# A change to a kernel

A Trainium2 kernel in raw Bass. Each change is traced through the code before it is run; then its result is given, and at the end why.

## The inputs

From the reference program:

~~~python
kernel_name = 'mk_adaln_d2_jaxref_r4_72da56'
~~~

The reference program's inputs, by name, type and shape:

~~~text
L0_attn_x: float32 [8, 1024, 256]
L0_attn_ln_gamma: float32 [256]
L0_attn_ln_beta: float32 [256]
L0_attn_light_qkv_w: float32 [256, 1536]
L0_attn_light_out_w: float32 [512, 256]
L0_attn_q_route_tok: float32 [256]
L0_attn_kv_route_tok: float32 [256]
L0_attn_heavy_gamma: float32 [256]
L0_attn_heavy_q_w: float32 [256, 512]
L0_attn_heavy_kv_w: float32 [8, 128, 256]
L0_attn_heavy_null_kv: float32 [2, 8, 64]
L0_attn_heavy_out_w: float32 [512, 256]
L0_attn_null_q_token: float32 [256]
L0_ffn_Win: float32 [256, 64]
L0_ffn_bin_: float32 [64]
L0_ffn_W1: float32 [64, 16]
L0_ffn_b1: float32 [64, 16]
L0_ffn_W2: float32 [64, 16]
L0_ffn_b2: float32 [64]
L0_ffn_Wout: float32 [64, 256]
L0_ffn_bout: float32 [256]
L0_c: float32 [8, 256]
L0_wmod: float32 [256, 1536]
L1_attn_Wq: float32 [256, 256]
L1_attn_Wk: float32 [256, 256]
L1_attn_Wv: float32 [256, 256]
L1_attn_q_gamma: float32 [16]
L1_attn_q_beta: float32 [16]
L1_attn_k_gamma: float32 [16]
L1_attn_k_beta: float32 [16]
L1_attn_Wo: float32 [256, 256]
L1_attn_bo: float32 [256]
L1_ffn_w1: float32 [1024, 256]
L1_ffn_b1: float32 [1024]
L1_ffn_w2: float32 [256, 1024]
L1_ffn_b2: float32 [256]
L1_c: float32 [8, 256]
L1_wmod: float32 [256, 1536]
~~~

## The kernel

This version passes the check below. Parts that the changes do not touch are left out, as marked.

~~~python
from contextlib import ExitStack
import math
import numpy as np
import concourse.bass as bass
from concourse import mybir
F32 = mybir.dt.float32
BF16 = mybir.dt.bfloat16
I32 = mybir.dt.int32
U32 = mybir.dt.uint32
ALU = mybir.AluOpType
ACT = mybir.ActivationFunctionType
AX_X = mybir.AxisListType.X
P = 128
B, N, D = 8, 1024, 256
T = N // P
KD = D // P
H0, DH = 8, 64
HD = H0 * DH
WIN = 64
NPAD = N + 2 * WIN
NQ = 256
NITER, EPS, EPS0, DECAY = 20, 0.03, 4.0, 0.7
EFF_K = min(NQ * 9.0 / 8.0, N)
# ... lines 24 to 30 stand in the diff
ZONE_B = 13648
ARENA = 22864
MU, INNER = 64, 16
# ... lines 34 to 42 left out
def at(base, start, shape, dt=F32):
    n = int(np.prod(shape))
    v = base[:, start:start + (n if dt != BF16 else n // 2)]
    if dt != F32:
        v = v.bitcast(dt)
    names = " ".join(f"x{i}" for i in range(len(shape)))
    return v.rearrange(f"p ({names}) -> p {names}", **{f"x{i}": s for i, s in enumerate(shape)})
def zone(base, start):
    pos = [start]
    def view(shape, dt=F32):
        v = at(base, pos[0], shape, dt)
        pos[0] += int(np.prod(shape)) // (2 if dt == BF16 else 1)
        assert pos[0] <= ARENA
        return v
    return view
# ... lines 58 to 64 stand in the diff
def steps_of(key):
    return STEPS[key[0] if key[0] in STEPS else (key[0], key[2])]
def schedule():
# ... lines 68 to 78 left out
    order, done, credit, pace = [], {}, 0.0, 1.0
    lanes = [first, second]
    def turn(lane):
        key = lanes[lane][0]
# ... lines 83 to 89 stand in the diff
        if n + 1 == steps_of(key):
            lanes[lane].pop(0)
        return True
# ... lines 93 to 105 left out
def take(stages):
    live, left = {}, {}
    for key in ORDER:
        if key[0] not in stages:
            continue
        if key not in live:
            live[key], left[key] = stages[key[0]](key[1], key[2]), steps_of(key)
        next(live[key])
        left[key] -= 1
        if left[key] == 0:
            assert next(live[key], None) is None, key
# ... lines 117 to 124 left out
    return (n + 1) % 2 == 1
def qkv_counts(c):
    uses = qkv_uses(c)
# ... lines 128 to 140 stand in the diff
    def __call__(self, name):
        self.held.append(self.stack.enter_context(self.nc.semaphore(name)))
        return self.held[-1]
# ... lines 144 to 149 left out
def adaln_kernel(nc, a, out):
    ctx = ExitStack()
    with ctx:
        sem = Semaphores(nc)
        in_h, hn_stat, hn_var, hn_pow, hn_out = (sem(n) for n in ("in_h", "hn_stat", "hn_var", "hn_pow", "hn_out"))
        setup_sem, route_sem, pick_sem = Semaphores(nc), Semaphores(nc), Semaphores(nc)
        def sb(name, shape, dt=F32):
            return ctx.enter_context(nc.sbuf_tensor(name, shape, dt))
        def dram(name, shape, dt=F32):
            return nc.dram_tensor(name, shape, dt, kind="Internal").ap()
# ... lines 160 to 165 stand in the diff
        cmask = sb("cmask", [P, P], BF16)
        cols = sb("cols", [P, NCOLS])
        rows = sb("rows", [P, NROWS])
        modc = sb("modc", [P, 6 * KD, B])
        wqkv = sb("wqkv", [P, KD, 3 * HD])
        wlo = sb("wlo", [P, HD // P, D])
        whq = sb("whq", [P, KD, HD])
        whk = sb("whk", [P, KD, HD])
        whv = sb("whv", [P, KD, HD])
        who = sb("who", [P, HD // P, D])
        nullk = sb("nullk", [P, H0 // 2])
        nullv = sb("nullv", [1, H0, DH])
        win = sb("win", [P, KD, P])
        wfo = sb("wfo", [P, D])
        wqk1 = sb("wqk1", [P, KD, 2 * D])
        wv1 = sb("wv1", [P, KD, D])
        wo1 = sb("wo1", [P, KD, D])
        w1T = sb("w1T", [P, KD, F1])
# ... lines 184 to 191 left out
        xn = sb("xn", [P, T, D])
        hTf = sb("hTf", [P, KD * NPAD])
# ... lines 194 to 198 left out
        arena = sb("arena", [P, ARENA])
        pb2 = [ctx.enter_context(nc.psum_tensor(f"pb{i}", [P, 2, 512], F32)) for i in range(4)]
        bank = [pb2[i // 2][:, i % 2, :] for i in range(8)]
# ... lines 202 to 377 left out
        UB = 4
# ... lines 379 to 485 left out
        pmax, smax, na, cm, cmt, part, lns, cnt, ndef, flag = (col(i) for i in range(10))
        thr, cand, acc = (col(16 + i) for i in range(3))
        thri, candi, acci = thr.bitcast(I32), cand.bitcast(I32), acc.bitcast(I32)
        row, row8 = at(arena, 2048, [P])[0:1, :], at(arena, 2176, [2 * B])[0:1, :]
# ... lines 490 to 499 left out
        for _ in range(NITER):
# ... lines 501 to 723 left out
        pick_sem.close()
        x_in, out_done = ([sem(f"{n}{c}") for c in range(2)] for n in ("x_in", "out_done"))
# ... lines 726 to 731 stand in the diff
            sem(n) for n in ("t_s0", "v_soft", "a_exp0", "v_rec0", "p_norm0", "t_turn0", "a_pt", "v_pt", "t_pv0", "a_on", "t_o0", "v_o0", "p_o0"))
        v_hset, v_hss, v_hrn, p_hrn, v_hrg, t_hx, a_nT, t_hp, a_hqk, p_hrot, v_hr2, v_hrot, t_hqkT, a_hqkT, v_vh = (
            sem(n) for n in ("v_hset", "v_hss", "v_hrn", "p_hrn", "v_hrg", "t_hx", "a_nT", "t_hp", "a_hqk", "p_hrot", "v_hr2", "v_hrot",
                             "t_hqkT", "a_hqkT", "v_vh"))
        t_hs, v_hmx, a_hexp, v_hrc, p_hn, t_hturn, v_hpt, t_hpv, a_ho, t_ho, v_hout = (
            sem(n) for n in ("t_hs", "v_hmx", "a_hexp", "v_hrc", "p_hn", "t_hturn", "v_hpt", "t_hpv", "a_ho", "t_ho", "v_hout"))
        n_stat, n_var, n_pow, n_out, t_n2, a_n2, v_n2, p_bias, p_btmp = (
# ... lines 739 to 750 stand in the diff
        kt = view([H0 // 2, NH + 2 * WIN])
        vt = view([TH + 1, H0, DH])
        sm = [view([2, 2 * P]) for _ in range(2)]
        pm = [view([2, 2 * P]) for _ in range(3)]
        pt = [view([4, P]) for _ in range(2)]
        onT = view([H0 // 2, P])
# ... lines 757 to 770 stand in the diff
        vh = view([2, H0, DH])
        HB = ZONE_B + 4100
        view = zone(arena, HB)
# ... lines 774 to 777 left out
        view = zone(arena, HB)
        ph = [view([NQ + 4])[:, 0:NQ + 1] for _ in range(4)]
        pth = [view([3, P]) for _ in range(2)]
        otT, hout = view([H0 // 2, P]), view([2, D])
        ssum, rn, mxh, smh, rch = (small[:, o:o + n] for o, n in ((0, 4), (4, 4), (8, 16), (56, 4), (60, 4)))
# ... lines 783 to 791 stand in the diff
        xadd2 = [xh[:, KD * NH + i * D:KD * NH + (i + 1) * D] for i in range(2)]
        xpair = xh[:, KD * NH:KD * NH + 2 * D].rearrange("p (t d) -> p t d", d=D)
# ... lines 794 to 807 left out
        def score_no(b, c, g, kt_, h):
            return (att_base(b, c, g) + kt_) * G1 + h
# ... lines 810 to 815 left out
        def width(c, kt_):
            q0 = max(kt_ * P - c * NH, 0)
            return q0, NH - q0
        with nc.Block() as block:
            @block.tensor
            def _(t):
# ... lines 822 to 842 left out
                def light(b, c):
# ... lines 844 to 1027 left out
                def mlp0(b, c):
# ... lines 1029 to 1053 left out
                def proj(b, c):
# ... lines 1055 to 1058 left out
                    for i in range(TH):
# ... lines 1060 to 1064 left out
                        mm.then_inc(t_qk1, 1)
# ... lines 1066 to 1071 left out
                            mm = t.matmul(bank[bk][:, 0:D], hT2[:, k, i * P:(i + 1) * P], wv1[:, k, :], start=k == 0, stop=k == KD - 1)
                        mm.then_inc(t_v1, 1)
                        left[bk] = [(v_v1, TH * H + i + 1)]
# ... lines 1075 to 1100 stand in the diff
                                mm = t.matmul(bank[bk][:, i * P:(i + 1) * P], qh[:, i * P:(i + 1) * P], kh_[:, k0 + i * P:k0 + (i + 1) * P],
                                              start=False, stop=True, skip_group_check=True)
                        elif kind == "A":
                            t.matmul(bank[bk][:, 0:P], qh[:, P:2 * P], kh_[:, k0:k0 + P], start=True, stop=True)
                            mm = t.matmul(bank[bk][:, P:4 * P], qh[:, 3 * P:4 * P], kh_[:, k0:k0 + 3 * P], start=True, stop=True)
                        elif kind == "B":
                            mm = t.matmul(bank[bk][:, 0:2 * P], qh[:, 2 * P:3 * P], kh_[:, k0:k0 + 2 * P], start=True, stop=True)
                        else:
                            i = int(kind[1])
                            mm = t.matmul(bank[bk], qh[:, i * P:(i + 1) * P], kh_[:, 0:NH], start=True, stop=True)
# ... lines 1111 to 1135 stand in the diff
                        q0, w_ = width(c, kt_)
                        if kt_ == 0:
                            for w in left[3]:
                                t.wait_ge(*w)
                        for h in range(G1):
                            pr = h // 2
                            pn = pair_no(b, c, g, kt_, pr)
                            if h % 2 == 0:
                                if kt_ >= TH * c:
                                    t.wait_ge(p_tri, tri_no(b, c, g, kt_, pr) + 1)
                                else:
                                    t.wait_ge(a_exp1, 2 * pn + 2)
                            t.matmul(bank[3][32 * h:32 * h + HD1 + 1, q0:NH], v1[:, kt_, G1 * g + h, :], pp[pn % 4][:, h % 2, 0:w_],
                                     start=kt_ == 0, stop=kt_ >= TH * c, skip_group_check=True).then_inc(t_pv1, 1)
                        left[3] = [(a_og, (2 * b + c) * NG + g + 1)]
                    def normalize(g):
                        G = (2 * b + c) * NG + g
                        for w in left[7]:
                            t.wait_ge(*w)
                        t.wait_ge(a_og, G + 1)
                        for i in range(TH):
                            mm = t.transpose(bank[7][:, i * P:(i + 1) * P], og[G % 2][:, i * P:(i + 1) * P], ident[:, :])
# ... lines 1158 to 1170 stand in the diff
                    for g in range(NG):
                        steps = TH * (c + 1)
# ... lines 1173 to 1185 stand in the diff
                    times_v(*last)
                    yield
                    normalize(NG - 1)
                    yield
                    for k in range(KD):
                        for w in left[7]:
                            t.wait_ge(*w)
                        t.wait_ge(v_oc, (2 * b + c + 1) * NG)
# ... lines 1194 to 1208 left out
                def mlp1(b, c):
# ... lines 1210 to 1244 left out
            def _(v):
# ... lines 1246 to 1253 left out
                def light(b, c):
# ... lines 1255 to 1429 left out
                def mlp0(b, c):
# ... lines 1431 to 1458 left out
                def proj(b, c):
# ... lines 1460 to 1468 left out
                    for i in range(TH):
                        v.wait_ge(p_sq, TH * H + i + 1)
                        ins = v.tensor_reduce(hs[:, 2 * H1 * i:2 * H1 * (i + 1)], T1[:, i].rearrange("p (h d) -> p h d", d=HD1), AX_X, ALU.add)
# ... lines 1472 to 1477 left out
                    v.wait_ge(a_sq, H + 1)
                    v.reciprocal(hs, hs).then_inc(v_rs, 1)
                    for u in range(5):
                        if u < 4:
                            i, i0 = u // 2, 2 * (u % 2)
                            x4, a4 = (w[:, i0:i0 + 2, i * D:(i + 1) * D].rearrange("p t (h d) -> p t h d", d=HD1) for w in (QC, T1))
                            tb = tabA[:, i, TH * c + i0:TH * c + i0 + 2].unsqueeze(2).broadcast_to([P, 2, H1, HD1])
                            v.tensor_tensor(a4, x4, tb, ALU.mult).then_inc(v_ta, 1)
# ... lines 1486 to 1516 stand in the diff
                    def fill(g, kind, h):
                        G = (2 * b + c) * NG + g
# ... lines 1519 to 1525 stand in the diff
                        elif kind == "A":
                            v.tensor_reduce(m[:, h, 1, 1:2], bk[:, 0:P], AX_X, ALU.max)
                            ins = v.tensor_reduce(m[:, h, 3, 1:2], bk[:, P:4 * P], AX_X, ALU.max)
                        elif kind == "B":
                            ins = v.tensor_reduce(m[:, h, 2, 1:2], bk[:, 0:2 * P], AX_X, ALU.max)
                        else:
                            i = int(kind[1])
# ... lines 1533 to 1547 stand in the diff
                        rc = small[:, 16 * (G % 2):16 * (G % 2) + 16].rearrange("p (t h) -> p t h", h=G1)
                        v.wait_ge(t_og, G + 1)
                        v.reciprocal(rc, ov[:, :, :, HD1]).then_inc(v_rec1, 1)
                        v.wait_ge(v_rec1, G + 1)
                        if g == 0 and G:
                            v.wait_ge(p_o1, TH * (2 * b + c))
                        v.tensor_tensor(oc[:, :, g * G1 * HD1:(g + 1) * G1 * HD1].rearrange("p t (h d) -> p t h d", d=HD1),
# ... lines 1555 to 1574 stand in the diff
                    yield
                    normalize(NG - 1)
                    yield
                    for k in range(KD):
                        yield
                    for i in range(TH):
                        t_ = TH * (2 * b + c) + i
                        v.wait_ge(t_o1, t_ + 1)
# ... lines 1583 to 1586 left out
                def mlp1(b, c):
# ... lines 1588 to 1606 left out
            def _(s):
# ... lines 1608 to 1620 left out
                def light(b, c):
# ... lines 1622 to 1640 left out
                    def soften(n):
# ... lines 1642 to 1647 left out
                        for j in range(2):
                            ins = s.activation(pm[n % 3][:, j], sm[n % 2][:, j], ACT.Exp, bias=nmx[:, 2 * sl + j:2 * sl + j + 1], scale=-1.0,
# ... lines 1650 to 1673 left out
                def heavy(b, _):
                    yield
                    yield
                    for j in range(4):
                        if j % 2:
                            s.wait_ge(t_hx, 4 * b + j + 1)
                            for k in range(KD):
                                ins = s.activation(nT[:, j // 2, k], bank[5 + j // 2][:, k * NQ:(k + 1) * NQ], ACT.Copy, scale=cols[:, C_HG + k:C_HG + k + 1])
                            ins.then_inc(a_nT, 1)
                        yield
                    def turn_qk(j):
                        bv = bank[6].rearrange("p (c q) -> p c q", q=P)
                        q0 = (j % 2) * P
# ... lines 1687 to 1736 left out
                def mlp0(b, c):
# ... lines 1738 to 1754 left out
                def proj(b, c):
                    H = 2 * b + c
                    yield from norm_half("proj", b, c)
# ... lines 1758 to 1765 stand in the diff
                        yield
                    for _ in range(4):
                        yield
                    s.wait_ge(v_hs, H + 1)
                    s.activation(hs, hs, ACT.Sqrt).then_inc(a_sq, 1)
# ... lines 1771 to 1783 stand in the diff
                        n, pn = score_no(b, c, g, kt_, h), pair_no(b, c, g, kt_, h // 2)
                        q0, w_ = width(c, kt_)
                        s.wait_ge(t_s1, n + 1)
                        if h % 2 == 0 and pn >= 4:
                            s.wait_ge(t_pv1, 2 * (pn - 3))
                        s.activation(pp[pn % 4][:, h % 2, 0:w_], bank[n % 3][:, 0:w_], ACT.Exp).then_inc(a_exp1, 1)
                    def take_out(g):
                        G = (2 * b + c) * NG + g
                        s.wait_ge(t_pv1, score_no(b, c, g, TH * (c + 1) - 1, G1 - 1) + 1)
                        if G >= 2:
                            s.wait_ge(t_og, G - 1)
                        if g < 2:
                            s.wait_ge(t_o1, TH * (2 * b + c))
                        s.activation(og[G % 2], bank[3], ACT.Copy).then_inc(a_og, 1)
                    for _ in fills(c):
                        yield
                    yield
                    for g in range(NG):
                        steps = TH * (c + 1)
                        for kt_ in range(steps):
                            for h in range(G1):
                                score(g, kt_, h)
                            if g > 0 and kt_ == 0:
                                take_out(g - 1)
                            yield
                    take_out(NG - 1)
                    yield
                    yield
                    for k in range(KD):
                        s.wait_ge(t_oc, 2 * (2 * b + c) + k + 1)
                        s.wait_ge(t_og, (2 * b + c + 1) * NG)
                        s.activation(ocT[:, k], bank[7], ACT.Copy).then_inc(a_oc, 1)
                        yield
                    for i in range(TH):
                        yield
                def mlp1(b, c):
# ... lines 1820 to 1826 stand in the diff
                                     bias=cols[:, C_FB1 + m:C_FB1 + m + 1]).then_inc(a_g, 1)
                        yield
# ... lines 1829 to 1837 left out
            def _(g):
# ... lines 1839 to 1848 left out
                def light(b, c):
# ... lines 1850 to 1873 left out
                def heavy(b, _):
# ... lines 1875 to 1888 left out
                    for j in range(6):
                        yield
                        if j < 4:
                            x4, r = (w.rearrange("p (h d) -> p h d", d=DH) for w in (hqk[:, j], rt1))
# ... lines 1893 to 1932 left out
                def mlp0(b, c):
# ... lines 1934 to 1954 left out
                def proj(b, c):
# ... lines 1956 to 1958 left out
                    for i in range(TH):
                        g.wait_ge(a_qc, TH * H + i + 1)
# ... lines 1961 to 1998 stand in the diff
                    for gr in range(NG):
                        for kt_ in range(TH * (c + 1)):
                            if kt_ >= TH * c:
                                for pr in range(2):
                                    pn = pair_no(b, c, gr, kt_, pr)
                                    p2 = pp[pn % 4][:, :, 0:P]
                                    g.wait_ge(a_exp1, 2 * pn + 2)
                                    g.affine_select(out=p2, in_=p2, pattern=[[0, 2], [1, P]], compare_op=ALU.is_ge, fill=0.0, base=0,
                                                    channel_multiplier=-1).then_inc(p_tri, 1)
                            yield
                    yield
                    yield
                    for k in range(KD):
                        yield
                    for i in range(TH):
                        x = xt[:, TH * c + i]
                        g.wait_ge(v_o1, TH * (2 * b + c) + i + 1)
                        g.tensor_tensor(x, x, oc[:, i % 2], ALU.add).then_inc(p_o1, 1)
                        yield
                def mlp1(b, c):
# ... lines 2019 to 2038 left out
            def _(sp):
                def load_x(b, c):
# ... lines 2041 to 2046 stand in the diff
                        load_x(0, 1)
                        load_gates(0, 3, 4, gate3_in)
                    else:
                        sp.wait_ge(p_o1, 2 * TH * b)
                        sp.wait_ge(heavy_in, 16 * b)
                    load_gates(b, 0, 3, gates_in)
                    sp.dma_start(heavy_d.rearrange("(t p) d -> p t d", p=P), rows[:, R_NULL:R_NULL + D].unsqueeze(1).broadcast_to([P, T, D])).then_inc(fill_in, 16)
                    yield
                def heavy(b, _):
                    if b:
                        sp.wait_ge(p_w2, 2 * TH * b)
# ... lines 2058 to 2060 left out
                    for j in range(2):
                        sp.wait_ge(scattered[j], 16 * (b + 1))
                    sp.wait_ge(t_hT, 4 * (b + 1))
# ... lines 2064 to 2075 stand in the diff
                        yield
                    sp.wait_ge(p_w2, TH * (H + 1))
                    sp.dma_start(out[b:b + 1, c * NH:(c + 1) * NH].rearrange("o (t p) d -> p (o t) d", p=P), xt[:, TH * c:TH * c + TH, :]).then_inc(out_done[c], 16)
                    if b + 1 < B:
# ... lines 2080 to 2086 stand in the diff
        sem.close()
def kernel(**inputs):
    import concourse.bacc as bacc
# ... lines 2090 to 2096 left out
    arrays = {
# ... lines 2098 to 2110 left out
        "cols": np.concatenate([two(p("ln_gamma")), two(p("ln_beta")), two(p("heavy_gamma")),
                                np.tile(f("bin_"), 2)[:, None], pair(f("W1")), pair(f("b1")), pair(f("W2")),
# ... lines 2113 to 2147 left out
~~~

## The check

Each version is built for the chip and then run in the instruction-level simulator with its race detector on. The run must end, and the outputs must be finite and agree with the reference within bounds. A version can fail by a data race, a semaphore race, a deadlock, NaN or inf, wrong values, a read of memory that it has not written, or a refusal by the build. The simulator fills memory that was never written with NaN and refuses most reads of bytes that still belong to an earlier tile.

## Change 1, to the kernel above

~~~diff
--- before.py
+++ after.py
@@ -24,7 +24,8 @@
 H1, HD1 = 16, 16
 G1 = 4
 NG = H1 // G1
-HS = 2 * HD1
+KS = 6 * HD1
+KA = KS + 2
 F1 = 1024
 FT = F1 // P
 NH, TH = N // 2, T // 2
@@ -58,7 +59,7 @@
 STEPS = {
     "begin": 1, "start": 1, ("light", 0): 17 + 2 * (UNITS + 6), ("light", 1): 12 + 2 * (UNITS + 6),
     ("att", 0): 12 + 1 + 16 + 2 + 6, ("att", 1): 28 + 1 + 32 + 2 + 6,
-    "heavy": 61, ("mlp0", 0): 31, ("mlp0", 1): 23, ("proj", 0): 41, ("proj", 1): 41,
+    "heavy": 61, ("mlp0", 0): 31, ("mlp0", 1): 23, ("proj", 0): 37, ("proj", 1): 37,
     ("mlp1", 0): 25, ("mlp1", 1): 24, "hnorm": 10,
 }
 PACE = {("light", 0): 1.0, ("light", 1): 0.9, ("att", 0): 0.75, ("att", 1): 2.1}
@@ -83,7 +84,7 @@
         n = done.get(key, 0)
         if n == 0 and key in gate and done.get(gate[key], 0) < steps_of(gate[key]):
             return False
-        if key[0] == "proj" and key[2] == 0 and n == 33 and done.get(("light", key[1], 1), 0) < steps_of(("light", key[1], 1)):
+        if key[0] == "proj" and key[2] == 1 and n == 36 and done.get(("att", key[1], 0), 0) < 21:
             return False
         order.append(key)
         done[key] = n + 1
@@ -128,13 +129,26 @@
     return (sum(k == "q" or on_act(n) for n, (k, *_) in enumerate(uses)), sum(k == "q" or not on_act(n) for n, (k, *_) in enumerate(uses)))
 QKV_A, QKV_V = ([qkv_counts(c)[i] for c in range(2)] for i in range(2))
 QKV_T = [len(qkv_uses(c)) for c in range(2)]
+SLOT_LOADS = [sum((NG * c + g) % 3 == s for c in range(2) for g in range(NG)) for s in range(3)]
+def slot(c, g):
+    return (NG * c + g) % 3
+def group_loaded(b, c, g):
+    before = sum(slot(*divmod(i, NG)) == slot(c, g) for i in range(NG * c + g + 1))
+    return 64 * (SLOT_LOADS[slot(c, g)] * b + before)
 def att_base(b, c, g):
     return b * NG * 3 * TH + c * NG * TH + g * TH * (c + 1)
 def fills(c):
     kinds = ["D"] + ["F0", "F1", "F2", "F3"] * c + ["A", "B"]
-    return [(kind, h) for kind in kinds for h in (2, 3, 0, 1)]
+    return [(kind, h) for kind in kinds for h in range(G1)]
 def fill_base(b, c, g):
     return NG * (b * (len(fills(0)) + len(fills(1))) + (len(fills(0)) if c else 0)) + g * len(fills(c))
+def fills_beside(c, kt, h):
+    free = TH * (c + 1) - 2
+    if kt >= free:
+        return []
+    n, part = len(fills(c)), -(-len(fills(c)) // free)
+    mine = fills(c)[part * kt:min(part * kt + part, n)]
+    return [f for j, f in enumerate(mine) if j * G1 // part == h]
 class Semaphores:
     def __init__(self, nc):
         self.nc, self.stack, self.held = nc, ExitStack(), []
@@ -160,6 +174,8 @@
         mod_d = dram("mod_d", (B, 12 * D))
         h_d = dram("h_d", (B * N, D))
         heavy_d = dram("heavy_d", (N, D))
+        split_q = dram("split_q", (H1, 6, HD1, N), BF16)
+        split_k = dram("split_k", (H1, 3, HD1, N), BF16)
         ident = sb("ident", [P, P])
         identb = sb("identb", [P, P], BF16)
         wmask = sb("wmask", [P, 3, 2 * P])
@@ -726,6 +742,8 @@
         gates_in, gate3_in, fill_in, heavy_in = (sem(n) for n in ("gates_in", "gate3_in", "fill_in", "heavy_in"))
         g_in, rope_in = ([sem(f"{n}{j}") for j in range(4)] for n in ("g_in", "rope_in"))
         scattered = [sem(f"scattered{j}") for j in range(2)]
+        split_out = [[sem(f"split_out{c}{m}") for m in range(2)] for c in range(2)]
+        slot_in = [sem(f"slot_in{s}") for s in range(3)]
         t_hT, a_hT, v_hT, p_zero, t_qkv, a_qkv, v_qkv, p_halo = (
             sem(n) for n in ("t_hT", "a_hT", "v_hT", "p_zero", "t_qkv", "a_qkv", "v_qkv", "p_halo"))
         t_s0, v_soft, a_exp0, v_rec0, p_norm0, t_turn0, a_pt, v_pt, t_pv0, a_on, t_o0, v_o0, p_o0 = (
@@ -739,12 +757,13 @@
             sem(n) for n in ("n_stat", "n_var", "n_pow", "n_out", "t_n2", "a_n2", "v_n2", "p_bias", "p_btmp"))
         p_hv, v_hadd, t_win, a_s, a_rl, v_gt, t_wfo, v_xa, p_xa = (
             sem(n) for n in ("p_hv", "v_hadd", "t_win", "a_s", "a_rl", "v_gt", "t_wfo", "v_xa", "p_xa"))
-        t_qk1, a_qc, p_sq, t_v1, v_v1, v_hs, a_sq, v_rs, p_rot, p_pad, v_ta, v_r, t_sp, a_sp, v_sp = (
-            sem(n) for n in ("t_qk1", "a_qc", "p_sq", "t_v1", "v_v1", "v_hs", "a_sq", "v_rs", "p_rot", "p_pad", "v_ta", "v_r", "t_sp", "a_sp",
-                             "v_sp"))
-        p_clear, v_b3, t_mx, v_mx, v_ng, t_rt, v_rt, t_s1, a_exp1, p_tri, t_pv1, a_og, t_og, v_rec1, v_oc, t_oc, a_oc, t_o1, v_o1, p_o1 = (
-            sem(n) for n in ("p_clear", "v_b3", "t_mx", "v_mx", "v_ng", "t_rt", "v_rt", "t_s1", "a_exp1", "p_tri", "t_pv1", "a_og",
+        t_qk1, a_qc, p_sq, t_v1, v_v1, v_hs, a_sq, v_rs, p_rot, v_ta, v_r, t_sp, a_hi, v_rr, a_mi, p_lo = (
+            sem(n) for n in ("t_qk1", "a_qc", "p_sq", "t_v1", "v_v1", "v_hs", "a_sq", "v_rs", "p_rot", "v_ta", "v_r", "t_sp", "a_hi", "v_rr",
+                             "a_mi", "p_lo"))
+        p_one, v_b3, t_mx, v_mx, v_nm, v_nms, t_row, v_row, t_s1, a_exp1, p_tri, t_pv1, a_og, t_og, v_rec1, v_oc, t_oc, a_oc, t_o1, v_o1, p_o1 = (
+            sem(n) for n in ("p_one", "v_b3", "t_mx", "v_mx", "v_nm", "v_nms", "t_row", "v_row", "t_s1", "a_exp1", "p_tri", "t_pv1", "a_og",
                              "t_og", "v_rec1", "v_oc", "t_oc", "a_oc", "t_o1", "v_o1", "p_o1"))
+        row_in = [sem(f"row_in{j}") for j in range(2)]
         t_w1, a_g, a_gel, t_w2, v_w2, p_w2 = (sem(n) for n in ("t_w1", "a_g", "a_gel", "t_w2", "v_w2", "p_w2"))
         view = zone(arena, 0)
         qt = view([H0 // 2, 2, NH])
@@ -757,14 +776,16 @@
         xadd = view([D])
         nmx, sml, rcl = (small[:, o:o + 8] for o in (32, 40, 48))
         view = zone(arena, 0)
-        kT = view([NG, N])
-        qT = [view([NG, NH]), at(hTf, 0, [NG, NH])]
+        qa = [view([G1, NH], BF16) for _ in range(3)]
+        ka = [view([G1, N], BF16) for _ in range(2)] + [at(hTf, 0, [G1, N], BF16)]
         pp = [view([2, NH]) for _ in range(4)]
         ocT = view([KD, NH])
         og = [ocT[:, i] for i in range(2)]
         oc = view([TH, D])
-        nmT = [view([TH, P]) for _ in range(2)]
         nm = [view([G1, TH, 3]) for _ in range(2)]
+        nmf = [view([TH, G1]) for _ in range(2)]
+        nms = [view([TH, G1, 2], BF16) for _ in range(2)]
+        nmr = [view([NH], BF16) for _ in range(2)]
         view = zone(arena, ZONE_B)
         qz = view([H0 // 2, 2, NQ])
         kh = view([H0 // 2, NQ + 1])
@@ -783,9 +804,8 @@
         view = zone(arena, ZONE_B)
         sT, rl, gT = view([NH]), [view([NH]) for _ in range(2)], view([NH])
         view = zone(arena, ZONE_B)
-        QC, T1 = (view([TH, 2 * D]) for _ in range(2))
-        T2 = [view([2, D]) for _ in range(2)]
-        QKP = [view([TH, H1, HS]) for _ in range(2)]
+        QC, T1, T2 = (view([TH, 2 * D]) for _ in range(3))
+        parts = [view([4, NH], BF16) for _ in range(3)]
         hs = small[:, 512:512 + TH * 2 * H1]
         g1, xn2m = at(arena, ZONE_B, [FT, NH]), at(arena, ZONE_B + FT * NH, [TH, D])
         hT2 = xh[:, 0:KD * NH].rearrange("p (k n) -> p k n", k=KD)
@@ -1075,26 +1095,25 @@
                         yield
                     for _ in range(4 + 1 + 12):
                         yield
-                    t.wait_ge(p_pad, H + 1)
-                    for n in range(2 * NG):
-                        i2, g = divmod(n, NG)
+                    for n, m in enumerate((0, 2, 1, 3)):
                         bk = side_bank("proj", c)
                         for w in left[bk]:
                             t.wait_ge(*w)
-                        t.wait_ge(v_r, 4 * H + 2 * (i2 + 1))
+                        t.wait_ge(v_r, 4 * H + (2 if m < 2 else 4))
                         for i in range(TH):
-                            mm = t.transpose(bank[bk][:, i * P:(i + 1) * P], QKP[i2][:, i, g * G1:(g + 1) * G1, :].rearrange("p h d -> p (h d)"), ident[:, :])
+                            mm = t.transpose(bank[bk][:, i * P:(i + 1) * P], QC[:, i, m * P:(m + 1) * P], ident[:, :])
                         mm.then_inc(t_sp, 1)
-                        left[bk] = [(v_sp if n % 2 else a_sp, 4 * H + n // 2 + 1)]
+                        left[bk] = [(v_rr, 4 * H + n + 1)]
                         yield
                 def att(b, c):
                     mx = [fill_base(b, c, 0)]
                     k0 = c * NH
                     def fill(g, kind, h):
                         bk = 4 + mx[0] % 3
-                        qh, kh_ = qT[c][HS * h:HS * h + HD1, g], kT[HS * h:HS * h + HD1, g]
+                        qh, kh_ = qa[slot(c, g)][0:KS, h], ka[slot(c, g)][0:KS, h]
                         for w in left[bk]:
                             t.wait_ge(*w)
+                        t.wait_ge(slot_in[slot(c, g)], group_loaded(b, c, g))
                         if kind == "D":
                             t.matmul(bank[bk], identb[:, :], cmask[:, :].unsqueeze(1).broadcast_to([P, TH, P]), start=True, stop=True)
                             for i in range(TH):
@@ -1111,25 +1130,25 @@
                         mm.then_inc(t_mx, 1)
                         mx[0] += 1
                         left[bk] = [(v_mx, mx[0])]
-                    def add_max(g):
+                    def row_of(g):
                         G = (2 * b + c) * NG + g
                         for w in left[7]:
                             t.wait_ge(*w)
-                        t.matmul(bank[7], ident[:, :], qT[c][:, g], start=True, stop=True)
-                        t.wait_ge(v_ng, G + 1)
+                        t.wait_ge(v_nms, G + 1)
                         for i in range(TH):
-                            mm = t.matmul(bank[7][:, i * P:(i + 1) * P], nmT[g % 2][:, i], ident[:, :], start=False, stop=True, skip_group_check=True)
-                        mm.then_inc(t_rt, 1)
-                        left[7] = [(v_rt, G + 1)]
+                            mm = t.matmul(bank[7][0:2 * G1, i * P:(i + 1) * P], nms[g % 2][:, i].rearrange("p h s -> p (h s)"), identb[:, :], start=True, stop=True)
+                        mm.then_inc(t_row, 1)
+                        left[7] = [(v_row, G + 1)]
                     def score(g, kt_, h):
+                        G = (2 * b + c) * NG + g
                         n = score_no(b, c, g, kt_, h)
                         q0, w_ = width(c, kt_)
                         bk = n % 3
                         for w in left[bk]:
                             t.wait_ge(*w)
                         if kt_ == 0:
-                            t.wait_ge(v_rt, (2 * b + c) * NG + g + 1)
-                        t.matmul(bank[bk][:, 0:w_], kT[HS * h:HS * h + HD1 + 1, g, kt_ * P:(kt_ + 1) * P], qT[c][HS * h:HS * h + HD1 + 1, g, q0:NH],
+                            t.wait_ge(row_in[G % 2], 16 * (G // 2 + 1))
+                        t.matmul(bank[bk][:, 0:w_], ka[slot(c, g)][0:KA, h, kt_ * P:(kt_ + 1) * P], qa[slot(c, g)][0:KA, h, q0:NH],
                                  start=True, stop=True).then_inc(t_s1, 1)
                         left[bk] = [(a_exp1, n + 1)]
                     def times_v(g, kt_):
@@ -1158,13 +1177,12 @@
                         mm.then_inc(t_og, 1)
                         left[7] = [(v_oc, G + 1)]
                     if c == 0:
-                        left[3] = left[3] + [(v_b3, b + 1)]
-                    t.wait_ge(a_sp, 4 * (2 * b + c + 1))
-                    t.wait_ge(v_sp, 4 * (2 * b + c + 1))
+                        left[3] = left[3] + [(v_b3, 2 * b + 1)]
+                        t.wait_ge(p_one, 2 * (b + 1))
                     for kind, h in fills(c):
                         fill(0, kind, h)
                         yield
-                    add_max(0)
+                    row_of(0)
                     yield
                     t.wait_ge(v_v1, TH * (2 * b + c + 1))
                     last = None
@@ -1173,13 +1191,14 @@
                         for kt_ in range(steps):
                             for h in range(G1):
                                 score(g, kt_, h)
-                                if g + 1 < NG and kt_ < steps - 1:
-                                    fill(g + 1, *fills(c)[G1 * kt_ + h])
+                                if g + 1 < NG:
+                                    for f in fills_beside(c, kt_, h):
+                                        fill(g + 1, *f)
                                 if h == 1 and last is not None:
                                     times_v(*last)
                             last = (g, kt_)
-                            if g + 1 < NG and kt_ == steps - 1:
-                                add_max(g + 1)
+                            if g + 1 < NG and kt_ == steps - 2:
+                                row_of(g + 1)
                             if g > 0 and kt_ == 1:
                                 normalize(g - 1)
                             yield
@@ -1486,31 +1505,25 @@
                             yield
                         if u > 0:
                             i, i0 = (u - 1) // 2, 2 * ((u - 1) % 2)
-                            a3 = T1[:, i0:i0 + 2, i * D:(i + 1) * D]
-                            q4 = QKP[i][:, i0:i0 + 2, :, 0:HD1]
-                            a4 = a3.rearrange("p t (h d) -> p t h d", d=HD1)
+                            a3, b3 = (w[:, i0:i0 + 2, i * D:(i + 1) * D] for w in (T1, T2))
+                            q4, a4 = (w[:, i0:i0 + 2, i * D:(i + 1) * D].rearrange("p t (h d) -> p t h d", d=HD1) for w in (QC, T1))
                             rs4 = hs.rearrange("p (t h) -> p t h", t=TH)[:, i0:i0 + 2, i * H1:(i + 1) * H1].unsqueeze(3).broadcast_to([P, 2, H1, HD1])
                             tc4 = tabC[:, i, TH * c + i0:TH * c + i0 + 2].unsqueeze(2).broadcast_to([P, 2, H1, HD1])
                             chain0 = 12 * H + (min(u, 3) + 1 + 2 * (u - 1))
                             v.wait_ge(p_rot, 4 * H + u)
                             v.wait_ge(v_ta, chain0)
-                            v.tensor_tensor(a3, a3, T2[(u - 1) % 2], ALU.add).then_inc(v_ta, 1)
+                            v.tensor_tensor(a3, a3, b3, ALU.add).then_inc(v_ta, 1)
                             v.wait_ge(v_ta, chain0 + 1)
                             v.wait_ge(v_rs, 2 * H + 2)
                             v.tensor_tensor(a4, a4, rs4, ALU.mult).then_inc(v_ta, 1)
                             yield
                             v.wait_ge(v_ta, chain0 + 2)
-                            if H:
-                                v.wait_ge(t_sp, 2 * NG * H)
                             v.tensor_tensor(q4, a4, tc4, ALU.add).then_inc(v_r, 1)
                             yield
-                    for n in range(2 * NG):
-                        i2, g = divmod(n, NG)
+                    for n, m in enumerate((0, 2, 1, 3)):
                         bk = side_bank("proj", c)
-                        if n % 2:
-                            v.wait_ge(t_sp, 2 * NG * H + n + 1)
-                            v.wait_ge(p_o0, 2 * TH * (b + 1))
-                            v.tensor_copy(kT[:, g, c * NH:(c + 1) * NH] if i2 else qT[c][:, g], bank[bk]).then_inc(v_sp, 1)
+                        v.wait_ge(a_hi, 4 * H + n + 1)
+                        v.tensor_tensor(T1[:, m], bank[bk], parts[0][:, m], ALU.subtract).then_inc(v_rr, 1)
                         yield
                 def att(b, c):
                     mx = [fill_base(b, c, 0)]
@@ -1519,7 +1532,7 @@
                         bk = bank[4 + mx[0] % 3]
                         m = nm[g % 2]
                         if (kind, h) == fills(c)[0] and G >= 2:
-                            v.wait_ge(v_ng, G - 1)
+                            v.wait_ge(v_nm, 2 * G - 3)
                         v.wait_ge(t_mx, mx[0] + 1)
                         if kind == "D":
                             ins = v.tensor_reduce(m[:, h, :, 0], bk.rearrange("p (i k) -> p i k", k=P), AX_X, ALU.max)
@@ -1533,15 +1546,20 @@
                             ins = v.tensor_reduce(m[:, h, i, 2:3], bk, AX_X, ALU.max)
                         ins.then_inc(v_mx, 1)
                         mx[0] += 1
-                    def add_max(g):
+                    def row_of(g):
                         G = (2 * b + c) * NG + g
                         v.wait_ge(v_mx, mx[0])
                         if G >= 2:
-                            v.wait_ge(t_rt, G - 1)
-                        v.tensor_reduce(nmT[g % 2].rearrange("p i (h d) -> p h i d", d=HS)[:, :, :, HD1], nm[g % 2][:, :, :, 0:2 + c], AX_X, ALU.max,
-                                        negate=True).then_inc(v_ng, 1)
-                        v.wait_ge(t_rt, G + 1)
-                        v.tensor_copy(qT[c][:, g], bank[7]).then_inc(v_rt, 1)
+                            v.wait_ge(t_row, G - 1)
+                        v.tensor_reduce(nmf[g % 2], nm[g % 2][:, :, :, 0:2 + c].rearrange("p h i s -> p i h s"), AX_X, ALU.max, negate=True).then_inc(v_nm, 1)
+                        v.wait_ge(v_nm, 2 * G + 1)
+                        v.tensor_copy(nms[g % 2][:, :, :, 0], nmf[g % 2]).then_inc(v_nm, 1)
+                        v.wait_ge(v_nm, 2 * G + 2)
+                        v.tensor_tensor(nms[g % 2][:, :, :, 1], nmf[g % 2], nms[g % 2][:, :, :, 0], ALU.subtract).then_inc(v_nms, 1)
+                        v.wait_ge(t_row, G + 1)
+                        if G >= 2:
+                            v.wait_ge(row_in[G % 2], 16 * (G // 2))
+                        v.tensor_copy(nmr[g % 2][0:2 * G1, :], bank[7][0:2 * G1, :]).then_inc(v_row, 1)
                     def normalize(g):
                         G = (2 * b + c) * NG + g
                         ov = bank[7].rearrange("p (t h d) -> p t h d", h=G1, d=2 * HD1)
@@ -1555,20 +1573,25 @@
                                         ov[:, :, :, 0:HD1], rc.unsqueeze(3).broadcast_to([P, TH, G1, HD1]), ALU.mult).then_inc(v_oc, 1)
                     if c == 0:
                         v.memset(bank[3], 0.0).then_inc(v_b3, 1)
-                        v.wait_ge(p_clear, b + 1)
+                        v.wait_ge(p_o0, 2 * TH * (b + 1))
+                        for j in range(2):
+                            ins = v.memset(nm[j][:, :, 0, 1], -3e38)
+                        ins.then_inc(v_b3, 1)
                     for kind, h in fills(c):
                         fill(0, kind, h)
                         yield
-                    add_max(0)
+                    v.wait_ge(v_b3, 2 * (b + 1))
+                    row_of(0)
                     yield
                     for g in range(NG):
                         steps = TH * (c + 1)
                         for kt_ in range(steps):
-                            if g + 1 < NG and kt_ < steps - 1:
+                            if g + 1 < NG:
                                 for h in range(G1):
-                                    fill(g + 1, *fills(c)[G1 * kt_ + h])
-                            if g + 1 < NG and kt_ == steps - 1:
-                                add_max(g + 1)
+                                    for f in fills_beside(c, kt_, h):
+                                        fill(g + 1, *f)
+                                if kt_ == steps - 2:
+                                    row_of(g + 1)
                             if g > 0 and kt_ == 1:
                                 normalize(g - 1)
                             yield
@@ -1758,8 +1781,6 @@
                     for i in range(TH):
                         bk = side_bank("proj", c)
                         s.wait_ge(t_qk1, TH * H + i + 1)
-                        if H and i == 0:
-                            s.wait_ge(v_r, 4 * H)
                         s.activation(QC[:, i], bank[bk], ACT.Copy).then_inc(a_qc, 1)
                         yield
                         side_bank("proj", c)
@@ -1771,13 +1792,14 @@
                     yield
                     for _ in range(12):
                         yield
-                    for n in range(2 * NG):
-                        i2, g = divmod(n, NG)
+                    for n, m in enumerate((0, 2, 1, 3)):
                         bk = side_bank("proj", c)
-                        if n % 2 == 0:
-                            s.wait_ge(t_sp, 2 * NG * H + n + 1)
-                            s.wait_ge(p_o0, 2 * TH * (b + 1))
-                            s.activation(kT[:, g, c * NH:(c + 1) * NH] if i2 else qT[c][:, g], bank[bk], ACT.Copy).then_inc(a_sp, 1)
+                        s.wait_ge(t_sp, 4 * H + n + 1)
+                        if H:
+                            s.wait_ge(split_out[1 - c][m % 2], 144 * (b + c))
+                        s.activation(parts[0][:, m], bank[bk], ACT.Copy).then_inc(a_hi, 1)
+                        s.wait_ge(v_rr, 4 * H + n + 1)
+                        s.activation(parts[1][:, m], T1[:, m], ACT.Copy).then_inc(a_mi, 1)
                         yield
                 def att(b, c):
                     def score(g, kt_, h):
@@ -1820,7 +1842,7 @@
                     H = 2 * b + c
                     banks = MLP1_BANKS[c]
                     yield from norm_half("mlp1", b, c, banks)
-                    s.wait_ge(t_sp, 2 * NG * (2 * b + 2))
+                    s.wait_ge(p_lo, 4 * (2 * b + 2))
                     for m in range(FT):
                         s.wait_ge(t_w1, FT * H + m + 1)
                         s.activation(g1[:, m], bank[banks[m % len(banks)]], ACT.Identity if c == 0 else ACT.Gelu,
@@ -1961,38 +1983,33 @@
                         g.tensor_tensor(T1[:, i], QC[:, i], QC[:, i], ALU.mult).then_inc(p_sq, 1)
                         yield
                         yield
-                    if H:
-                        g.wait_ge(t_sp, 2 * NG * H)
-                    g.memset(QKP[0][:, :, :, HD1:HS].rearrange("p t h d -> p (t h) d"), 0.0)
-                    g.memset(QKP[1][:, :, :, HD1:HS].rearrange("p t h d -> p (t h) d"), 1.0).then_inc(p_pad, 1)
                     for _ in range(5):
                         yield
                     for u in range(5):
                         if u < 4:
                             i, i0 = u // 2, 2 * (u % 2)
-                            x4 = QC[:, i0:i0 + 2, i * D:(i + 1) * D].rearrange("p t (h d) -> p t h d", d=HD1)
-                            b4 = T2[u % 2].rearrange("p t (h d) -> p t h d", d=HD1)
+                            x4, b4 = (w[:, i0:i0 + 2, i * D:(i + 1) * D].rearrange("p t (h d) -> p t h d", d=HD1) for w in (QC, T2))
                             tb = lambda lo, hi: tabB[:, i, TH * c + i0:TH * c + i0 + 2, lo:hi].unsqueeze(2).broadcast_to([P, 2, H1, hi - lo])
                             if H and u == 0:
                                 g.wait_ge(v_r, 4 * H)
-                            if u >= 2:
-                                g.wait_ge(v_ta, 12 * H + min(u - 1, 3) + 2 * u - 2)
                             g.tensor_tensor(b4[:, :, :, 0:half], x4[:, :, :, 1:HD1:2], tb(0, half), ALU.mult)
                             g.tensor_tensor(b4[:, :, :, half:HD1], x4[:, :, :, 0:HD1:2], tb(half, HD1), ALU.mult).then_inc(p_rot, 1)
                             yield
                         if u > 0:
                             yield
                             yield
-                    for _ in range(2 * NG):
+                    for n, m in enumerate((0, 2, 1, 3)):
+                        g.wait_ge(a_mi, 4 * H + n + 1)
+                        g.tensor_tensor(parts[2][:, m], T1[:, m], parts[1][:, m], ALU.subtract).then_inc(p_lo, 1)
                         yield
                 def att(b, c):
                     if c == 0:
+                        pair_of_ones = float(np.array(0x3F803F80, np.uint32).view(np.float32))
                         g.wait_ge(t_o0, 2 * TH * (b + 1))
-                        g.wait_ge(p_o0, 2 * TH * (b + 1))
-                        for i in range(2):
-                            g.memset(nmT[i], 0.0)
-                            ins = g.memset(nm[i][:, :, 0, 1], -3e38)
-                        ins.then_inc(p_clear, 1)
+                        g.wait_ge(p_lo, 4 * (2 * b + 1))
+                        for ones in (at(arena, 3 * G1 * NH // 2, [G1 * N])[KS:KA], hTf[KS:KA, 0:G1 * N // 2]):
+                            g.memset(ones, pair_of_ones).then_inc(p_one, 1)
+                        g.wait_ge(p_one, 2 * (b + 1))
                     for _ in fills(c):
                         yield
                     yield
@@ -2041,6 +2058,23 @@
                     sp.dma_start(xt[:, TH * c:TH * c + TH, :], a["x"][b:b + 1, c * NH:(c + 1) * NH].rearrange("o (t p) d -> p (o t) d", p=P)).then_inc(x_in[c], 16)
                 def load_gates(b, lo, hi, landed):
                     sp.dma_start(gates[:, lo:hi, :], mod_d[b:b + 1, :].rearrange("o (j d) -> o j d", d=D)[:, 2 + 3 * lo:3 * hi:3, :].partition_broadcast(P)).then_inc(landed, 16)
+                def load_group(b, c, g):
+                    heads = slice(g * G1, (g + 1) * G1)
+                    sp.wait_ge(split_out[c][g // 2], 144 * (b + 1))
+                    if c:
+                        sp.wait_ge(split_out[0][g // 2], 144 * (b + 1))
+                    i = NG * c + g
+                    if i >= 3:
+                        sp.wait_ge(t_pv1, score_no(b, *divmod(i - 3, NG), TH * ((i - 3) // NG + 1) - 1, G1 - 1) + 1)
+                    landed = slot_in[slot(c, g)]
+                    sp.dma_start(qa[slot(c, g)][0:KS], split_q[heads, :, :, c * NH:(c + 1) * NH].rearrange("h r d n -> (r d) h n")).then_inc(landed, 16)
+                    for r0, n in ((0, 3), (3, 2), (5, 1)):
+                        sp.dma_start(ka[slot(c, g)][r0 * HD1:(r0 + n) * HD1, :, 0:(c + 1) * NH],
+                                     split_k[heads, 0:n, :, 0:(c + 1) * NH].rearrange("h r d n -> (r d) h n")).then_inc(landed, 16)
+                def put_row(b, c, g):
+                    G = (2 * b + c) * NG + g
+                    sp.wait_ge(v_row, G + 1)
+                    sp.dma_start(qa[slot(c, g)][KS:KA], nmr[g % 2][0:2 * G1, :]).then_inc(row_in[G % 2], 16)
                 def begin(b, _):
                     if b == 0:
                         load_x(0, 0)
@@ -2064,12 +2098,47 @@
                     sp.dma_start(xn[:, :, :], heavy_d.rearrange("(t p) d -> p t d", p=P)).then_inc(heavy_in, 16)
                     yield
                 def proj(b, c):
-                    for _ in range(40):
-                        yield
-                    if c == 1 and b + 1 < B:
-                        sp.wait_ge(t_n2, 2 * (6 * b + 4))
-                        sp.dma_start(xn[:, :, :], h_d[(b + 1) * N:(b + 2) * N, :].rearrange("(t p) d -> p t d", p=P)).then_inc(in_h, 16)
-                    yield
+                    H = 2 * b + c
+                    for _ in range(33):
+                        yield
+                    for n, m in enumerate((0, 2, 1, 3)):
+                        heads = slice((m % 2) * P // HD1, (m % 2 + 1) * P // HD1)
+                        for i, row in [(0, 0), (0, 1), (0, 2), (1, 3), (1, 4), (2, 5)] if m < 2 else [(0, 0), (1, 1), (2, 2)]:
+                            if i == 0 and row == 0:
+                                sp.wait_ge(a_hi, 4 * H + n + 1)
+                            elif i == 1 and row in (1, 3):
+                                sp.wait_ge(a_mi, 4 * H + n + 1)
+                            elif i == 2:
+                                sp.wait_ge(p_lo, 4 * H + n + 1)
+                            dst = (split_q if m < 2 else split_k)[heads, row, :, c * NH:(c + 1) * NH]
+                            sp.dma_start(dst, parts[i][:, m]).then_inc(split_out[c][m % 2], 16)
+                        if c == 1 and n == 3:
+                            load_group(b, 1, 0)
+                            if b + 1 < B:
+                                sp.wait_ge(t_n2, 2 * (6 * b + 4))
+                                sp.dma_start(xn[:, :, :], h_d[(b + 1) * N:(b + 2) * N, :].rearrange("(t p) d -> p t d", p=P)).then_inc(in_h, 16)
+                        yield
+                def att(b, c):
+                    if c == 0:
+                        sp.wait_ge(t_o0, 2 * TH * (b + 1))
+                    for g in range(3):
+                        if c == 0 or g > 0:
+                            load_group(b, c, g)
+                    for _ in fills(c):
+                        yield
+                    put_row(b, c, 0)
+                    yield
+                    for g in range(NG):
+                        for kt_ in range(TH * (c + 1)):
+                            if g > 0 and kt_ == 0 and g + 2 < NG:
+                                load_group(b, c, g + 2)
+                            if g + 1 < NG and kt_ == TH * (c + 1) - 2:
+                                put_row(b, c, g + 1)
+                            yield
+                    yield
+                    yield
+                    for _ in range(KD + TH):
+                        yield
                 def mlp1(b, c):
                     H = 2 * b + c
                     for _ in range(steps_of(("mlp1", b, c)) - 1):
@@ -2080,7 +2149,7 @@
                         sp.wait_ge(out_done[c], 16 * (b + 1))
                         load_x(b + 1, c)
                     yield
-                take({"begin": begin, "heavy": heavy, "proj": proj, "mlp1": mlp1})
+                take({"begin": begin, "heavy": heavy, "proj": proj, "att": att, "mlp1": mlp1})
                 for c in range(2):
                     sp.wait_ge(out_done[c], 16 * B)
         nc.all_engine_barrier()
~~~

### Trace

1. The hunks, in order.
- Constants: `HS` goes; `KS = 6 * HD1` = 96 and `KA = KS + 2` = 98. `ZONE_B = 13648` stays as context.
- `STEPS` for proj goes from 41 to 37. The gate moves to proj c=1, n==36, on att(b,0) having 21 steps done.
- New helpers: `slot`, `group_loaded`, `fills_beside`.
- DRAM `split_q`, `split_k`; semaphores `split_out`, `slot_in`, `row_in`, `p_one`, `v_nm`, `v_nms`, `t_row`, `v_row`, `a_hi`, `v_rr`, `a_mi`, `p_lo`.
- Arena zone 0: `qa`, `ka`, `nmf`, `nms`, `nmr` replace `kT`, `qT`, `nmT`. Zone B: `T2` grows, `parts` replaces `QKP`.
- TensorE: four transposes from `QC` per half, fills with K=96, scores with K=98, `row_of` in bank 7.
- VectorE: residual subtraction, `row_of`. ScalarE: `parts[0]`, `parts[1]`. GpSimd: `parts[2]`, ones. SP: split stores, group loads, row puts.

2. Step counts. Proj loses four steps, since 8 transposes become 4: 41 − 4 = 37. SP yields 33 + 4 = 37. Att c=0 on SP: 12 fills, 1, 16, 2, then KD + TH = 6, total 37, equal to `12 + 1 + 16 + 2 + 6`. These agree.

3. `fills_beside` for c=0: n=12, free=2, part=6. kt=0 takes fills 0 to 5; j*4//6 gives h = 0,0,1,2,2,3. kt=1 takes 6 to 11. For c=1: n=28, free=6, part=5; kt=5 takes 25 to 27, so every fill runs once. `row_of(g+1)` at kt = steps−2 therefore follows all fills of that group on TensorE and VectorE.

4. Can SP block for ever at proj(b,1) step 36? `load_group(b, 1, 0)` has i=4 and waits for `t_pv1` of group 1 of att(b,0). That last product is issued by TensorE at att step 21, in group 2, kt=0, h=1. The gate guarantees steps 0 to 20 are already in the order. Row 2 was put at step 19, and group 3 was loaded at step 17. Step 21 needs neither the new load nor a later SP action, so no cycle shows here.

5. Semaphore increments. Each load makes one `qa` DMA and three `ka` DMAs, 64 on `slot_in`, which is what `group_loaded` counts. Reuse of a slot waits for `t_pv1` of the group three earlier. Each `split_out[c][m%2]` receives 6 + 3 stores, 144 per batch, matching `144 * (b + 1)`. ScalarE waits for the full 144 before rewriting `parts[0]`, and the later parts follow through `a_hi` and `a_mi`. Those counts hold.

6. `ones`: partitions 96 and 97 of both arena `ka` and of `hTf`. The start 3*4*512//2 = 3072 is where `ka` begins, after three `qa` of 1024 words. TensorE waits for `p_one` 2(b+1). The later loads touch partitions 0 to 95 only, so the ones survive. Closed.

7. Row order in `put_row`. The source partitions are (h s): h0 hi, h0 lo, h1 hi, and so on. The destination `qa[...][KS:KA]` runs r, then h. Taken in flat order, r=0 would receive h0hi, h0lo, h1hi, h1lo. Head 0 would then subtract h0hi + h2hi, and head 1 only low parts. Such a shift is constant over keys for each query, so normalisation cancels it unless exp overflows or underflows. The score bound is not printed, so this is a possible fault, not a certain one. Whether the builder accepts [2,4,512] against [8,512] is not shown either.

8. Does zone 0 still end below zone B? The views in words:
- `qa` 3 × 1024 = 3072, end 3072.
- `ka` 2 × 2048, end 7168 (the third is in `hTf`, 2048 of 2304 words).
- `pp` 4 × 1024, end 11264.
- `ocT` 2 × 512, end 12288.
- `oc` 4 × 256, end 13312.
- `nm` 2 × 48, end 13408.
- `nmf` 2 × 16, end 13440.
- `nms` 2 × 16, end 13472.
- `nmr` 2 × 256, end 13984.

The old list ended at 13408. The new one passes 13648 by 336 words. The only printed guard is `assert pos[0] <= ARENA`, and 13984 is below 22864, so the build does not stop there.

9. What lies there? `nmr[0]` is 13472 to 13728 and `nmr[1]` is 13728 to 13984, on partitions 0 to 7. `QC` starts at 13648, so QC[:, 0, 0:336] is shared. `sT` and `g1[:, 0]` also start at 13648.

10. Are the users alive together? The gate requires att(b,0) to have 21 steps before proj(b,1) takes its last, so those lanes are meant to run beside each other. In att(b,0), `row_of(0)` is step 12, `row_of(1)` step 15 and `row_of(2)` step 19, all before proj(b,1) step 36, whose transposes read `QC`. The lane order is left out, so the exact overlap cannot be set down. If the rows come before proj fills `QC`, the second lane's earlier `sT` is at risk; later, `g1` of mlp1 stands on the same words during attention.

11. Does a wait order them? VectorE writes `nmr` after `t_row`, and for G ≥ 2 after `row_in`; neither names a zone B reader or writer. SP then reads it: `sp.dma_start(qa[...][KS:KA], nmr[g % 2][0:2 * G1, :])`. ScalarE's `s.activation(QC[:, i], bank[bk], ACT.Copy)` waits for `t_qk1`, and the change removed its `v_r` wait. VectorE's `v.tensor_tensor(q4, a4, tc4, ALU.add)` writes QC[:, 0] after `v_ta` only. Neither waits for `row_in` itself, so unless a chain through TensorE, which does wait for it, covers the pair, a row DMA in flight and a `QC` write are unordered. The Trainium skill's DMA page gives only the full completion count as proof that a DMA is done. GpSimd's reads of `QC` for `p_rot` have no direct wait on the `nmr` write either.

12. Where a chance ordering holds, the bf16 row still replaces fp32 data in partitions 0 to 7 of `QC`, or the reverse, giving wrong values.

13. Weighing: the overlap of 336 words is certain arithmetic. Two lanes using it without a mutual wait should be met first as a data race; wrong values rank second, and the row order of step 7 below that. The forecast is failure by a race on `nmr` against zone B.

Verdict before the run: it fails with a data race (chance of passing: 6 in 100).

### Result

The version failed with a data race.

~~~text
RaceCondition: Single-core race (core 0)
WRITE(arena) without proper synchronization with prior op READ(arena) which is Activation instruction #258, but this WRITE is only synchronized with Activation instructions through #256.
Prior Instruction I-36385 : ACT Activation wait:S[v_gt]>=13 out=[dt.float32@arena_set+14160:[[22864, 128], [1, 512]]] in=[dt.float32@arena_set+13648:[[22864, 128], [1, 512]], dt.float32@cols_set+19:[[40, 128], [1, 1]], dt.float32@cols_set+11:[[40, 128], [1, 1]], 0] func=ActivationFunctionType.Relu  update:S[a_rl]++1
Current Instruction I-25220 : DVE TensorCopy wait:S[t_row]>=1 out=[dt.bfloat16@arena_set+26944:[[45728, 8], [1, 512]]] in=[dt.float32@pb3_set+512:[[1024, 8], [1, 512]]]  update:S[v_row]++1
~~~

## Trying a fix

Steps 8 to 11 found it. DVE I-25220 writes `nmr[0]`: bf16 offset 26944 is word 13472, ending at 13728. ACT I-36385 reads `sT` from 13648, so 80 words meet; its output at 14160 is `rl[0]`. The rows need space inside zone 0, as zone B already ends at `ARENA`.

~~~diff
--- before.py
+++ after.py
@@ -786,5 +786,5 @@
         nmf = [view([TH, G1]) for _ in range(2)]
         nms = [view([TH, G1, 2], BF16) for _ in range(2)]
-        nmr = [view([NH], BF16) for _ in range(2)]
+        nmr = [at(og[i], 0, [NH], BF16) for i in range(2)]
         view = zone(arena, ZONE_B)
         qz = view([H0 // 2, 2, NQ])
~~~

Zone 0 now ends at 13472. VectorE writes row G after its `t_og` wait of G - 1, when `og[G % 2]` is free; `take_out` rewrites it after `t_pv1`, which follows TensorE's `row_in` wait. For groups 0 and 1 VectorE has passed `t_o1`. The new risks are the bitcast of a view and these transitive orders. The row order of step 7 stays and may yet give wrong values, if scores are large. Chance of passing: 66 in 100.

The patched version passed the check.

The run passed, so the race is gone and `at(og[i], 0, [NH], BF16)` builds. It was not run on a chip. The patch cures the fault without a new wait: the rows leave zone B's words for `og` buffers that are idle then. Given up is separate storage for `nmr`, which now depends on when `og` and `ocT` are in use. `zone` still checks only `ARENA`; a bound at `ZONE_B` on the attention views of zone 0 would catch their next overrun.

The try's sentence on groups 0 and 1 is false for `att(0, 0)`: VectorE has passed no `t_o1` wait there. The try also left out the light attention, whose `pm[2]` and `pt[0]` lie on the words of `og[0]` and `og[1]`. The printed wait before the first row of each batch is VectorE's for `p_o0`; that it covers all users of those words rests on left-out lines and on the passing run.

## Why change 1 failed

Two views laid by hand over the same words of one arena are one memory; where their users share partitions and one of them writes, they need an order or disjoint words. The rule comes from the code's views and the message. Before the change zone 0 ended at 13408, 240 words below zone B, so the two were disjoint. On a chip the copy can overwrite `sT` before it is read: the Trainium skill's overview calls unsynchronised access to the same memory a real hazard (not run).

The trace in hindsight. The forecast was right. Steps 8 and 9 decided it: 13984 − 13648 = 336 words, recounted correct, with `sT` named.

Step 5 is false in "Reuse of a slot waits for `t_pv1` of the group three earlier": that wait is under `if i >= 3`, so each batch's first three loads lack it. Step 11 is false in "after `v_ta` only": the same unit also waits for `p_rot` and `v_rs`. Step 12 is too strong: a chance ordering gives wrong values only where shared words are overwritten before their last read.

Steps 10 and 11 rested on the left-out lane order; the pair worked out there was `QC`, but the reported pair is `sT`, the risk that step 10 left conditional. The patched version keeps the row order of step 7 and passes, so under the check's inputs that order does not fail; what it does on a chip is not run.

To carry over. When a change resizes or adds views in a hand-laid arena, add up the zone's end in words against the start of the next zone whose users can be live at the same time, since an assertion on the whole arena does not catch the overlap.
